# A change to a kernel

A Trainium2 kernel in raw Bass. Each change is traced through the code before it is run; then its result is given, and at the end why.

## The inputs

From the reference program:

~~~python
kernel_name = 'mk_pixart_seq_d4_seqx_r4_d05e4d'
~~~

The reference program's inputs, by name, type and shape:

~~~text
x: float32 [2, 1024, 256]
ctx_1024: float32 [2, 64, 256]
cond_1024: float32 [2, 256]
L0_xcond_Wq: float32 [256, 256]
L0_xcond_bq: float32 [256]
L0_xcond_Wkv: float32 [256, 512]
L0_xcond_bkv: float32 [512]
L0_xcond_Wp: float32 [256, 256]
L0_xcond_bp: float32 [256]
L0_xcond_Wss_q: float32 [256, 512]
L0_xcond_bss_q: float32 [512]
L0_xcond_Wss_kv: float32 [256, 512]
L0_xcond_bss_kv: float32 [512]
L1_xcond_ln_gamma: float32 [256]
L1_xcond_ln_beta: float32 [256]
L1_xcond_Wq: float32 [256, 256]
L1_xcond_Wk: float32 [256, 256]
L1_xcond_Wv: float32 [256, 256]
L1_xcond_router_W: float32 [768, 3]
L1_xcond_router_b: float32 [3]
L1_xcond_e_w1: float32 [3, 768, 512]
L1_xcond_e_b1: float32 [3, 512]
L1_xcond_e_w2: float32 [3, 512, 256]
L1_xcond_e_b2: float32 [3, 256]
L1_xcond_gate_w1: float32 [768, 256]
L1_xcond_gate_b1: float32 [256]
L1_xcond_gate_w2: float32 [256, 256]
L1_xcond_gate_b2: float32 [256]
L1_xcond_out_w: float32 [256, 256]
L1_xcond_out_b: float32 [256]
L2_xcond_W_mod: float32 [256, 1536]
L2_xcond_b_mod: float32 [1536]
L2_xcond_W_qkv: float32 [256, 768]
L2_xcond_b_qkv: float32 [768]
L2_xcond_W_proj: float32 [256, 256]
L2_xcond_b_proj: float32 [256]
L2_xcond_W_qc: float32 [256, 256]
L2_xcond_b_qc: float32 [256]
L2_xcond_W_kvc: float32 [256, 512]
L2_xcond_b_kvc: float32 [512]
L2_xcond_W_cproj: float32 [256, 256]
L2_xcond_b_cproj: float32 [256]
L2_xcond_W_mlp1: float32 [256, 1024]
L2_xcond_b_mlp1: float32 [1024]
L2_xcond_W_mlp2: float32 [1024, 256]
L2_xcond_b_mlp2: float32 [256]
L3_xcond_w_ada: float32 [256, 2304]
L3_xcond_b_ada: float32 [2304]
L3_xcond_w_qkv: float32 [256, 768]
L3_xcond_b_qkv: float32 [768]
L3_xcond_w_so: float32 [256, 256]
L3_xcond_b_so: float32 [256]
L3_xcond_w_q: float32 [256, 256]
L3_xcond_b_q: float32 [256]
L3_xcond_w_kv: float32 [256, 512]
L3_xcond_b_kv: float32 [512]
L3_xcond_w_co: float32 [256, 256]
L3_xcond_b_co: float32 [256]
L3_xcond_w_m1: float32 [256, 2048]
L3_xcond_b_m1: float32 [2048]
L3_xcond_w_m2: float32 [1024, 256]
L3_xcond_b_m2: float32 [256]
~~~

## The kernel

This version passes the check below. Parts that the changes do not touch are left out, as marked.

~~~python
from contextlib import ExitStack
import numpy as np
import concourse.bass as bass
import concourse.mybir as mybir
F32 = mybir.dt.float32
F32R = mybir.dt.float32r
ALU = mybir.AluOpType
ACT = mybir.ActivationFunctionType
X = mybir.AxisListType.X
P = 128
D = 256
KC = D // P
# ... lines 13 to 15 left out
NB = 2
# ... lines 17 to 21 left out
S = 64
SHIFT = 64
E = 3
RH = 512
MC = E * RH // P
# ... lines 27 to 73 left out
def build(nc, out, g):
    es = ExitStack()
    with es:
# ... lines 77 to 147 left out
        (wq0, wp0, w1, w2, wv2, wg1, wg2, wout, wqk2), e0 = weights(RA, [
            ("wq0", [P, KC, D]), ("wp0", [P, KC, D]), ("w1", [P, E, KC, RH]),
            ("w2", [P, MC, D]), ("wv2", [P, KC, D]), ("wg1", [P, KC, D]), ("wg2", [P, KC, D]), ("wout", [P, KC, D]),
# ... lines 151 to 203 left out
        w2p = [at("w2hi", [P, MC, D], F32R, RC1 + 12 * K1), at("w2lo", [P, MC, D], F32R, RA + 16 * K1)]
# ... lines 205 to 234 left out
        ps = es.enter_context(nc.psum_tensor("ps", [P, 8, 512], F32))
# ... lines 236 to 256 left out
        weight_hi, e_split, hs1_hi, hs1_lo, re_done = (sem(n) for n in ("weight_hi", "e_split", "hs1_hi", "hs1_lo", "re_done"))
# ... lines 258 to 317 left out
        def _(sp):
# ... lines 319 to 355 left out
            for b in range(B):
                sp.wait_ge(w2_done, b * 2 * MC + 2 * MC)
# ... lines 358 to 382 left out
        def _(pe):
# ... lines 384 to 492 left out
            for b in range(B):
                v_ctx, kw = v_ctx2[:, b, :, :, :], kw2[:, b, :, :]
                def keep_busy(bank, times):
                    for _ in range(times):
                        pe.matmul(ps[:, bank, :], filler[:, 0:P], filler[:, :], start=True, stop=True)
# ... lines 498 to 525 left out
                    for c in range(KC):
                        if sources[c + 1] is not None:
                            pe.wait_ge(*sources[c + 1])
                        for t in range(TB):
                            ins = pe.matmul(ps[:, bank + t // 2, t % 2 * D:(t % 2 + 1) * D], src[:, k, c, t * P:(t + 1) * P], w[:, c, :],
                                            start=False, stop=c == KC - 1 and t % 2 == 1)
                            if c == KC - 1 and t % 2:
                                ins.then_inc(y_turned, 1)
                def context_attention(i, norm, col, wq, step, w):
                    t0, h0, u0 = b * T + T // 2 * i, b * 2 * NB + NB * i, b * 2 * N_CU + N_CU * i
                    def token_scores(j):
                        if j % 2:
                            pe.wait_ge(cm_read, t0 + j)
                        for t in range(2 * j, 2 * j + 2):
                            for c in range(KC):
                                for r in range(4):
                                    rows, o = slice(32 * r, 32 * r + 32), t % 2 * D + c * P
                                    ins = pe.matmul(ps[:, 4 * (j // 2) + r, o:o + P], qT[rows, t // TB, c, t % TB * P:(t % TB + 1) * P],
                                                    kpair[rows, c, :, :].rearrange("p h s -> p (h s)"), start=True, stop=True)
                        ins.then_inc(cm_ready, 1)
                    def turn_maxima(k):
                        pe.wait_ge(cm_read, t0 + 2 * (k + 1))
                        for t in range(TB):
                            ins = pe.transpose(ps[:, 6 * k, t * P:(t + 1) * P], mxw[:, TB * k + t, :], ident[:, :])
                        ins.then_inc(cm_turned, 1)
                    def key_scores(u):
                        k, c = u // KC, u % KC
                        if u:
                            pe.wait_ge(cs_exp, 2 * (u0 + u))
                        else:
                            pe.wait_ge(maxT_ready, h0 + 1)
                        for r in range(4):
                            rows = slice(32 * r, 32 * r + 32)
                            pe.matmul(ps[:, r, :], kpair[rows, c, :, :].rearrange("p h s -> p (h s)"), qT[rows, k, c, :], start=True, stop=False)
                        if u == KC:
                            pe.wait_ge(maxT_ready, h0 + NB)
                        for r in range(4):
                            rows = slice(32 * r, 32 * r + 32)
                            ins = pe.matmul(ps[:, r, :], minus_max[rows, c, :], maxT[rows, k, :], start=False, stop=True)
                        ins.then_inc(cs_ready, 1)
                    def sums(u):
                        bank = (4, 6, 4, 0)[u]
                        pe.wait_ge(cs_exp, 2 * (u0 + u) + 2)
                        if u == 0:
                            pe.wait_ge(cm_read, t0 + T // 2)
                        if u == 2:
                            pe.wait_ge(co_ready, u0 + 1)
                        for r in range(4):
                            ins = pe.matmul(ps[32 * r:32 * r + 32, bank + 1, :], ones_pair[:, :], ctxT[:, u % 2, r, :], start=True, stop=True)
                        ins.then_inc(csum_done, 1)
                    def values(u):
                        bank = (4, 6, 4, 0)[u]
                        for r in range(4):
                            ins = pe.matmul(ps[32 * r:32 * r + 32, bank, :], v_ctx[:, i, 4 * (u % KC) + r, :], ctxT[:, u % 2, r, :], start=True, stop=True)
                        ins.then_inc(cpv_done, 1)
                    led = i == 0 and b > 0
                    if not led:
                        if i == 0:
                            pe.wait_ge(set_dve, 14)
                        if i == 1:
                            keep_busy(4, 5)
                        ln(norm, 0)
                        if i == 1:
                            keep_busy(4, 2)
                        if i == 0:
                            pe.wait_ge(wq_ld, 2 * 16)
                        query(i, 0, col, wq)
                        if i == 0:
                            pe.wait_ge(set_act, 7)
                        ln(norm, 1)
                    pe.wait_ge(qT_ready, b * 2 * N_Q + 2 * i + 1)
                    pe.wait_ge(kpair_ready, b * 2 + i + 1)
                    if led:
                        linear(6, wq, 0, hT[:, 1], (hT_ready, b * 2 * N_HT + 2 * (col + 1))).then_inc(q_done, 1)
                        pe.wait_ge(x_final, b * NB)
                        token_scores(0)
                    else:
                        token_scores(0)
                        linear(6, wq, 0, hT[:, 1], (hT_ready, b * 2 * N_HT + 2 * (col + 1))).then_inc(q_done, 1)
                        token_scores(1)
# ... lines 606 to 611 stand in the diff
                    key_scores(0)
                    token_scores(3)
                    key_scores(1)
                    sums(0)
                    turn_maxima(1)
                    values(0)
                    key_scores(2)
                    sums(1)
                    values(1)
                    key_scores(3)
                    sums(2)
                    values(2)
                    sums(3)
                    values(3)
                    row = (R_BP0, R_BCP)[i]
                    projection(row, 0, w, oT, 2, (None, (co_ready, u0 + 2), None))
                    projection(row, 1, w, oT, 4 + 2 * i, ((co_ready, u0 + 3 - i), (co_ready, u0 + 3), (co_ready, u0 + 4)))
                    keep_busy(6 * (1 - i), 5)
                    ln(step + 1, 0, bank=2 * i)
                context_attention(0, 0, 0, wq0, 0, wp0)
                pe.wait_ge(ra_ld, b * N_RA + N_RA)
                n0, j0 = b * 2 * MC, b * 2 * E
                def evidence_scores(k):
                    pe.wait_ge(hT_ready, b * 2 * N_HT + 2 * (2 + k + 1))
                    if k == 1:
                        pe.wait_ge(hs1_hi, b * NB + NB)
                    for t in range(TB):
                        for c in range(KC):
                            ins = pe.matmul(ps[:, 3 + k, t * (S + E):(t + 1) * (S + E)], hT[:, k, c, t * P:(t + 1) * P], kw[:, c, :],
                                            start=c == 0, stop=c == KC - 1)
                    ins.then_inc(p1s_done, 1)
                def gate_tokens(k):
                    for m in range(KC):
                        for c in range(KC):
                            ins = pe.matmul(ps[:, 6 - 4 * k + m, :], wg1[:, c, m * P:(m + 1) * P], hT[:, k, c, :], start=c == 0, stop=False)
                    ins.then_inc(g0_done, 1)
                def turn_evidence(k):
                    pe.wait_ge(p1_ready, b * NB + k + 1)
                    pe.sem_inc(passed, 1)
                    for t in range(TB):
                        ins = pe.transpose(ps[:, 2 + 3 * k, t * P:(t + 1) * P], p1[:, k, t, :, :].rearrange("p a s -> p (a s)"), ident[:, :])
                    ins.then_inc(p1_turned, 1)
                def through_evidence(bank, m, k):
                    pe.matmul(ps[:, bank, :], vw[:, m * P:(m + 1) * P], p1T[:, k, :], start=False, stop=False)
                    return pe.matmul(ps[:, bank, :], vw[0:S, m * P:(m + 1) * P], p1lo[:, k, :], start=False, stop=True)
                def logits(k, tiles=range(TB)):
                    pe.wait_ge(p1T_ready, b * NB + k + 1)
                    if k == 0:
                        pe.wait_ge(vw_ready, b + 1)
                    for t in tiles:
                        rows, cols = slice(t * P, (t + 1) * P), slice(MC * P + D, MC * P + D + E)
                        pe.matmul(ps[:, 2 + 3 * k, t * E:(t + 1) * E], p1T[:, k, rows].bitcast(F32), vw[:, cols].bitcast(F32), start=True, stop=False)
                        ins = pe.matmul(ps[:, 2 + 3 * k, t * E:(t + 1) * E], p1lo[:, k, rows].bitcast(F32), vw[0:S, cols].bitcast(F32), start=False, stop=True)
                        if t == TB - 1:
                            ins.then_inc(lg_done, 1)
                def gate_evidence(k):
                    for m in range(KC):
                        ins = through_evidence(6 - 4 * k + m, MC + m, k)
                    ins.then_inc(g1_done, 1)
                def turn_logits(k):
                    pe.wait_ge(lg_ready, b * NB + k + 1)
                    if k == 1:
                        pe.wait_ge(pbc_ready, j0 + 2)
                    pe.sem_inc(passed, 1)
                    for t in range(TB):
                        ins = pe.transpose(ps[0:E, 3, t * P:(t + 1) * P], lg[:, k, t, :], ident[:, :])
                    ins.then_inc(lg_turned, 1)
                def spread_probability(k, e):
                    pe.wait_ge(pT_made, b * NB + k + 1)
                    if e == 2:
                        pe.wait_ge(pbc_ready, j0 + E * k + 1)
                    elif k == 1:
                        pe.wait_ge(g1_ready, b * NB + 2)
                    pe.matmul(ps[:, 2 + e % 2, :], sel_r[:, e, :], pT[:, 0, :], start=True, stop=False)
                    pe.matmul(ps[:, 2 + e % 2, :], sel_r[:, e, :], pT[:, 1, :], start=False, stop=True).then_inc(pbc_done, 1)
                def gate_out(k):
                    pe.wait_ge(g1_ready, b * NB + k + 1)
                    if k == 0:
                        pe.wait_ge(pbc_ready, j0 + 2 * E)
                    else:
                        pe.wait_ge(gT_ready, b * NB + 1)
                    for m in range(KC):
                        ins = linear(2 + m, wg2, m, g1[k])
                    ins.then_inc(g2_done, 1)
                def routed_out(k):
                    pe.wait_ge(re_done, j0 + E * k + E)
                    if k == 0:
# ... lines 699 to 705 stand in the diff
                    if n >= 2:
                        pe.wait_ge(h1_act, n0 + n - 1)
                    cols = slice(m % 4 * P, (m % 4 + 1) * P)
# ... lines 709 to 714 stand in the diff
                        pe.matmul(ps[:, n % 2, :], w1p[0][:, m // 4, c, cols], hTlo[:, k, c, :], start=False, stop=False)
                def hidden_evidence(n):
                    through_evidence(n % 2, n % MC, n // MC).then_inc(h1_done, 1)
                def expert_out(n):
                    j, m = n // 4, n % MC
                    if n == 0:
                        pe.wait_ge(g1_ready, b * NB + 1)
                    elif n == 4:
                        pe.wait_ge(lg_ready, b * NB + NB)
                    elif n % 4 == 0:
                        pe.wait_ge(re_done, j0 + j - 1)
                    pe.wait_ge(h1_ready, n0 + n + 1)
                    for c in range(KC):
                        for i, (w_, part) in enumerate(((w2p[0], rhi[n % 4][:, :]), (w2p[1], rhi[n % 4][:, :]), (w2p[0], rlo[:, n % 4, :]))):
                            ins = pe.matmul(ps[:, 6 - 2 * (j % 2) + c, :], w_[:, m, c * P:(c + 1) * P], part,
                                            start=n % 4 == 0 and i == 0, stop=n % 4 == 3 and i == 2)
                    ins.then_inc(w2_done, 1)
# ... lines 732 to 763 stand in the diff
                    elif n == 7:
                        turn_logits(1)
                    elif n == 8:
                        pe.wait_ge(pT_made, b * NB + NB)
                        pe.wait_ge(pbc_ready, j0 + E)
                        gate_tokens(1)
                        gate_evidence(1)
                    elif n == 9:
                        spread_probability(1, 0)
                        spread_probability(1, 1)
                    elif n == 10:
                        spread_probability(1, 2)
                    elif n == 11:
                        gate_out(0)
                    elif n == 13:
                        gate_out(1)
                    elif n == 15:
                        routed_out(0)
                    elif n == 17:
                        residual(1, 0, bank=2, whole=True)
                    elif n == 20:
                        ln(2, 0, bank=2)
                def values(k):
                    pe.wait_ge(hT_ready, b * 2 * N_HT + 2 * (4 + k + 1))
                    for t in range(TB):
                        for c in range(KC):
                            ins = pe.matmul(ps[:, 4 * k + 2 + t // 2, t % 2 * D:(t % 2 + 1) * D], hT[:, k, c, t * P:(t + 1) * P],
                                            wv2[:, c, :], start=c == 0, stop=c == KC - 1)
                    ins.then_inc(v_done, 1)
                values(0)
                routed_out(1)
                linear(0, wqk2, 0, hT[:, 0]).then_inc(full_done, 1)
                residual(1, 1)
                pe.wait_ge(v_ready, b * NB + 1)
                linear(2, wqk2, KC, hT[:, 0]).then_inc(full_done, 1)
                keep_busy(6, 9)
                ln(2, 1)
                keep_busy(6, 4)
                uses, keys = [0], [0]
                entry_of = {}
                def take():
                    n = uses[0]
                    uses[0] += 1
                    if n >= 2:
                        pe.wait_ge(ring_read, b * N_RING + n - 1)
                    return 2 * (n % 2)
                def take_key():
                    n = keys[0]
                    keys[0] += 1
                    if n >= 3:
                        pe.wait_ge(st_read, b * N_KEY + n - 2)
                    return 4 + n % 3
                def full_step(j):
                    qk, k, c = j // 2 % 2, j // 4, j % 2
                    ins = pe.matmul(ps[:, 4 + 2 * qk + k, :], wqk2[:, c, (qk * KC + 1) * P:(qk * KC + 2) * P], hT[:, k, c, :], start=c == 0, stop=c == KC - 1)
                    if j in (5, 7):
                        ins.then_inc(full_done, 1)
                def query_scores(p, u):
                    e, t = 1 - u % 2, u // 2
                    r = slice(64 * e, 64 * e + 3 * HD)
                    bank = take()
                    for half in range(2):
                        ins = pe.matmul(ps[:, bank + half, :], qx[r, p % 4, t * P:(t + 1) * P], kx[r, p % 4, half * 512:(half + 1) * 512],
                                        start=True, stop=True)
                    ins.then_inc(ring_ready, 1)
                def turn_maxima(p):
                    bank = take_key()
                    pe.wait_ge(mt_ready, b * NP + p + 1)
                    pe.transpose(ps[0:4 * T, bank, 0:P], mhl[:, p % 2, :, :, :].rearrange("p e i t -> p (e i t)").bitcast(F32), ident[:, :]).then_inc(st_ready, 1)
                def key_scores(p, u, half):
                    kc, e = u // 2, u % 2
                    r = slice(64 * e, 64 * e + KA)
                    bank = take_key()
                    entry_of[2 * T * p + u] = keys[0]
                    pe.matmul(ps[:, bank, :], kx[r, p % 4, kc * P:(kc + 1) * P], qx[r, p % 4, half * 512:(half + 1) * 512],
                              start=True, stop=True).then_inc(st_ready, 1)
                def weigh_values(w, part):
                    p, kc = w // T, w % T
                    pe.wait_ge(st_read, b * N_KEY + entry_of[2 * w + 1])
                    if kc == 0 and part == 0 and p >= 1:
# ... lines 844 to 866 left out
                keep_busy(7, 7)
                for n in range(-LEAD, UNITS):
# ... lines 869 to 880 left out
                    if m >= 4 and n < 4:
                        keep_busy(4 if m < 2 * T else 7, 3 if n < 0 else 1)
# ... lines 883 to 939 left out
                keep_busy(0, 3)
# ... lines 941 to 971 left out
                def window_tokens(u, part):
# ... lines 973 to 985 left out
                    for r in (part, 2 + part):
                        rows = slice(32 * r, 32 * r + 32)
# ... lines 988 to 994 left out
                def window_scores(u):
# ... lines 996 to 1003 left out
                    for odd in range(2):
                        for r in range(4):
                            rows = slice(32 * r, 32 * r + 32)
                            pe.matmul(ps[:, 4 + r, odd * P:(odd + 1) * P], kp3[rows, k, odd, c, o:o + P], qT[rows, k, c, o:o + P], start=True, stop=False)
                        for r in range(4):
                            rows = slice(32 * r, 32 * r + 32)
# ... lines 1010 to 1125 left out
                def down(n):
# ... lines 1127 to 1132 left out
                    for j in range(KC):
                        cols = slice(j * P, (j + 1) * P)
                        for i, (w, part) in enumerate(((hi[:, cols], prod_hi), (w3b_lo[:, m, cols], prod_hi), (hi[:, cols], prod_lo))):
# ... lines 1136 to 1139 left out
                keep_busy(6, 10)
                projection(R_B_SA, 1, wso, oT, 4, (None, (wo_ready, u0 + N_UNIT), None))
                top_scores(2)
                keep_busy(6, 8)
                for t in range(TB):
                    if t:
                        top_scores(t + 2)
                        keep_busy(5, 4)
                        top_turn_outputs(t - 1)
                        keep_busy(5, 10)
                    top_turn(t)
                    top_values(t)
                    if t == 0:
                        keep_busy(6, 5)
                        ln(6, 1)
                        keep_busy(6, 4)
                        query(2, 1, 14, wq3)
                keep_busy(5, 4)
# ... lines 1158 to 1164 left out
                keep_busy(5, 8)
                ln(7, 0, 6)
                keep_busy(5, 8)
# ... lines 1168 to 1218 left out
        def _(act):
# ... lines 1220 to 1252 left out
            for e in range(E + 1):
                act.wait_ge(set_pe, 10 + e)
                for bb in range(B):
                    r = slice(S * bb, S * bb + S)
                    if e == 0:
                        act.activation(vw2[r, bb, MC * P + D:MC * P + D + E], ps[r, 7, D:D + E], ACT.Copy)
                        ins = act.activation(vw2[r, bb, MC * P:MC * P + D], ps[r, 7, 0:D], ACT.Copy)
# ... lines 1260 to 1263 left out
            for b in range(B):
                mod = mod2[:, b, :]
                def ln(i, k, cols, bank=None, b=b):
                    bank = 4 * k if bank is None else bank
                    act.wait_ge(ln_turned, b * 2 * N_LN + 2 * i + k + 1)
                    def evict(dst, c):
                        if cols is None:
                            return act.activation(dst, ps[:, bank + c, :], ACT.Copy)
                        table, scale, bias = cols
# ... lines 1273 to 1280 left out
                    if i == 1:
                        for c in range(KC):
                            ins = evict(high(c), c)
                        ins.then_inc(hs1_hi, 1)
# ... lines 1285 to 1294 left out
                def context_attention(i, norm, norm_cols, col, next_ln, cols):
# ... lines 1296 to 1318 left out
                    ln(next_ln, 0, cols, 2 * i)
# ... lines 1320 to 1329 left out
                def gate_hidden(k):
                    act.wait_ge(g1_done, b * NB + k + 1)
                    for m in range(KC):
                        ins = act.activation(g1[k][:, m, :], ps[:, 6 - 4 * k + m, :], ACT.Silu, bias=mod[:, M_HB + MC + m:M_HB + MC + m + 1])
# ... lines 1334 to 1339 left out
                n0 = b * NB * MC
# ... lines 1341 to 1343 left out
                for n in range(NB * MC):
                    m = n % MC
# ... lines 1346 to 1581 left out
        def _(dve):
# ... lines 1583 to 1615 left out
            def context_values(i, bank):
                for b in range(B):
                    for odd in range(2):
                        r = slice(S * odd, S * odd + S)
# ... lines 1620 to 1695 left out
            plus_biases(M_HB + MC, 2, E, 1, KC)
# ... lines 1697 to 1714 left out
            for b in range(B):
# ... lines 1716 to 1786 left out
                def tokens1_lo(k):
                    dve.wait_ge(hs1_hi, b * NB + k + 1)
# ... lines 1789 to 1807 left out
                n0, j0 = b * NB * MC, b * 2 * E
# ... lines 1809 to 1848 left out
                for n in range(NB * MC):
# ... lines 1850 to 1903 left out
                def low_part(qk, k):
                    dve.wait_ge(hi_ready, b * 6 + 2 * k + qk + 1)
                    col, r = (C_BQ2, C_BK2)[qk], slice(k * BLK, (k + 1) * BLK)
# ... lines 1907 to 2110 left out
        def _(pool):
# ... lines 2112 to 2120 left out
            for b in range(B):
# ... lines 2122 to 2137 left out
                for i, (parts, w, dims) in enumerate(((w1p, w1, "p e c n -> p (e c n)"), (w2p, w2, "p m n -> p (m n)"))):
                    hi, lo, whole = (t[(slice(None),) * len(t.shape)].rearrange(dims) for t in (parts[0], parts[1], w))
# ... lines 2140 to 2171 left out
                pool.wait_ge(h1_done, b * NB * MC + NB * MC)
                pool.wait_ge(w2_done, b * NB * MC + NB * MC)
# ... lines 2174 to 2301 left out
~~~

## The check

Each version is built for the chip and then run in the instruction-level simulator with its race detector on. The run must end, and the outputs must be finite and agree with the reference within bounds. A version can fail by a data race, a semaphore race, a deadlock, NaN or inf, wrong values, a read of memory that it has not written, or a refusal by the build. The simulator fills memory that was never written with NaN and refuses most reads of bytes that still belong to an earlier tile. The race detector takes semaphore waits and drains, with what follows from them, as order. Queue order serves between TensorE's matmuls and transposes, except in the row-tile case below; on another engine it does not order a compute instruction's write after an earlier compute instruction's read, whatever the distance. It also counts as data races, when nothing orders them, two engines on one PSUM bank and 32-partition quadrant, reads included; two matmuls from different row tiles of one tiling mode into one bank and quadrant; and two Pool instructions in which different Q7 cores both read or both write the same 16 partitions, the cores being counted from each operand's start partition. A wait on an engine's compute instruction covers its earlier compute instructions. Most reads of SBUF or PSUM bytes last written under another tensor's name are refused, padding included.

## Change 1, to the kernel above

~~~diff
--- before.py
+++ after.py
@@ -606,6 +606,7 @@
                     linear(7, wq, 1, hT[:, 1]).then_inc(q_done, 1)
                     if led:
                         token_scores(1)
+                        keep_busy(5, 9)
                     turn_maxima(0)
                     pe.wait_ge(qT_ready, b * 2 * N_Q + 2 * i + 2)
                     token_scores(2)
@@ -699,7 +700,7 @@
                         pe.wait_ge(gT_ready, b * NB + NB)
                     for m in range(KC):
                         linear(2 + 4 * k + m, wout, m, rT[k]).then_inc(y_done, 1)
-                def hidden_tokens(n):
+                def hidden_high(n):
                     k, m = n // MC, n % MC
                     if m == 0:
                         pe.wait_ge(hs1_hi, b * NB + k + 1)
@@ -709,6 +710,9 @@
                     for w_ in range(2):
                         for c in range(KC):
                             pe.matmul(ps[:, n % 2, :], w1p[w_][:, m // 4, c, cols], hs1[:, k, c, :], start=(w_, c) == (0, 0), stop=False)
+                def hidden_low(n):
+                    k, m = n // MC, n % MC
+                    cols = slice(m % 4 * P, (m % 4 + 1) * P)
                     if m == 0:
                         pe.wait_ge(hs1_lo, b * NB + k + 1)
                     for c in range(KC):
@@ -732,32 +736,39 @@
                 keep_busy(3, 4)
                 evidence_scores(0)
                 gate_tokens(0)
+                keep_busy(1, 4)
                 turn_evidence(0)
                 pe.wait_ge(e_split, b * 2 + 2)
-                hidden_tokens(0)
+                hidden_high(0)
+                hidden_high(1)
+                hidden_low(0)
                 pe.wait_ge(p1T_ready, b * NB + 1)
                 pe.wait_ge(vw_ready, b + 1)
                 gate_evidence(0)
                 hidden_evidence(0)
-                hidden_tokens(1)
+                hidden_low(1)
                 hidden_evidence(1)
                 ln(1, 1)
                 for n in range(2, 2 * MC + 2):
                     if n < 2 * MC:
-                        hidden_tokens(n)
+                        hidden_high(n)
+                        hidden_low(n)
                         if n == 2:
                             logits(0, (0, 1))
+                        elif n == 3:
+                            logits(0, (2, 3))
+                        elif n == 5:
+                            logits(1, (0, 1))
                         hidden_evidence(n)
                     expert_out(n - 2)
                     if n == 2:
-                        logits(0, (2, 3))
                         evidence_scores(1)
                     elif n == 4:
                         turn_evidence(1)
                         turn_logits(0)
                     elif n == 5:
                         spread_probability(0, 0)
-                        logits(1)
+                        logits(1, (2, 3))
                     elif n == 6:
                         spread_probability(0, 1)
                         spread_probability(0, 2)
~~~

### Trace

1. The hunks, in order.
   - 1a: `keep_busy(5, 9)` in the `led` branch of `context_attention`. It writes PSUM bank 5 and touches no semaphore.
   - 1b: `hidden_tokens` becomes `hidden_high`, with waits on `hs1_hi` and `h1_act`, bank `n % 2`.
   - 1c: `hidden_low` gets its own `k, m` and `cols`, the `hs1_lo` wait and the `hTlo` matmuls.
   - 1d: `keep_busy(1, 4)` after `gate_tokens(0)`, bank 1.
   - 1e: the first units run as high(0), high(1), low(0), evidence(0), low(1), evidence(1).
   - 1f: `logits(0, (2, 3))` moves from the end of n == 2 to the middle of n == 3. `logits(1, (0, 1))` moves to the middle of n == 5, and `logits(1, (2, 3))` stays where `logits(1)` stood. Banks 2 and 5, `lg_done`.

2. 1a: who last read bank 5? `led` means i == 0 and b > 0. Before the new matmuls the PE has waited for `qT_ready`, `kpair_ready`, `x_final >= b * NB`, the `hT_ready` condition handed to `linear(6, ...)`, and, inside `token_scores(1)`, `cm_read >= t0 + 1`. The default ln bank for k = 1 is `4 * k`, so banks 4 and 5 may have held the turned tokens. Their eviction produces `hT[:, 1]`, which `linear(6, ...)` and `linear(7, ...)` consume, so these readers come before. The previous batch's tail already puts `keep_busy(5, 8)` into this bank, and `x_final` follows its residual. The led ln and some tail lines are left out, so a further reader cannot be excluded, but none is printed.

3. 1a, after the filler: the next writer of bank 5 is `token_scores(2)`, with banks `4 * (2 // 2) + r` = 4 to 7 and `start=True`, on the same engine. The Trainium skill's TensorE page says matmuls start and complete in program order. The filler uses all 128 rows, so it is not another row tile of the 32-row mode. `linear(6)` and `linear(7)` use other banks. `token_scores(1)` uses banks 0 to 3, so no live score is overwritten.

4. 1d: does bank 1 still hold something for a reader? The last printed writer before it is `sums(3)` of context attention i = 1: `bank = 0`, so `ps[..., 1, :]`. Its reader normalises the output that `co_ready` announces. `projection(row, 1, ...)` waits up to `(co_ready, u0 + 4)`, the fourth and last unit, before this point. Later writers use banks 2 and 3 (projection 0 and ln 0), 6 and 7 (projection 1), and 0 (`keep_busy(6 * (1 - i), 5)` with i = 1). `evidence_scores(0)` takes bank 3 and `gate_tokens(0)` banks 6 and 7. Bank 1 is idle, and `hidden_high(1)` opens it afresh with `start=True`.

5. 1b and 1c: names and operands. `hidden_high` sets `k, m`, waits on `hs1_hi` when m == 0, waits on `h1_act` when n >= 2, and sets `cols`. `hidden_low` uses `m // 4`, `k`, `cols`, `n % 2` and `c`, all of them defined there. For n = 12, m = 0 and k = 1, so high waits for `b * NB + 2` of `hs1_hi` and low for the same of `hs1_lo`. For n = 1 no wait is needed in low, because low(0) waited on the queue just before. No wait was lost.

6. 1e: do two open groups disturb each other? The skill's PSUM page says that a starting matmul clears bits over its own 2 KiB bank only. High(0) opens bank 0 and high(1) opens bank 1. Low(0) and evidence(0) finish bank 0, then low(1) and evidence(1) finish bank 1. `gate_evidence(0)` adds into banks 6 and 7, opened by `gate_tokens(0)`. `h1_done` still rises in the order 0, 1. ScalarE reading bank 0 beside the PE in bank 1 meets no shared bank. Weights: `e_split >= b * 2 + 2` stands before high(0), and high(1) reads the same split weights. Correct sums.

7. 1f, k = 0: trip n = 2 now issues high(2), low(2), `logits(0, (0, 1))`, evidence(2), `expert_out(0)`, `evidence_scores(1)`. Trip n = 3 issues high(3), low(3), `logits(0, (2, 3))`, evidence(3), `expert_out(1)`. Does anything write bank 2 between the halves? `expert_out(0)` and `(1)` use banks 6 and 7, `evidence_scores(1)` bank 4, and the hidden units banks 0 and 1. Bank 2 is untouched. `lg_done` rises only at t == 3, before `turn_logits(0)` at n == 4 waits for `lg_ready`. New waits ahead of it are `h1_act >= n0 + 2` and the `evidence_scores(1)` waits. They rest on units 0 and 1 and on ln(1, 1), all issued earlier. Units 0 and 1 do not use logits.

8. 1f, k = 1: n = 4 ends with `turn_evidence(1)` into bank 5, which raises `p1_turned`. n = 5 issues high(5), low(5), `logits(1, (0, 1))`, evidence(5), `expert_out(3)`, `spread_probability(0, 0)`, `logits(1, (2, 3))`. The write into bank 5 waits `p1T_ready >= b * NB + 2`, which follows the eviction of those transposes. `expert_out(3)` has j = 0, so banks 6 and 7, and the spread writes bank 2. `expert_out(4)` is first in banks 4 and 5, at n = 6 after `lg_ready >= n_b + 2`. No overlap.

9. Can the earlier `p1T_ready` wait close a cycle? The PE now stands there before `h1_done` of unit 5, `w2_done` of unit 3 and `pbc_done` of the first spread. A cycle needs the eviction of p1T for k = 1 to wait, on its own queue or through other engines, for one of those. Its inputs, `p1_turned` and units up to 4, are all issued by then. The ScalarE and VectorE loop bodies that place the eviction are left out, so this cannot be settled from printed lines. None of them shows the cycle.

10. `lg_done` counts: one increment for each k, at t == 3, in the order k = 0 (n = 3), k = 1 (n = 5). Totals are unchanged, no wait value is altered, and no new semaphore appears. `keep_busy` operands match existing calls.

11. Forecast: the accesses close on waits that remain. The riskiest is the earlier `logits(1, (0, 1))` into bank 5, closed for data by `pe.wait_ge(p1T_ready, b * NB + k + 1)`. The residual doubt is a hang at that wait if the eviction is queued behind unit 5, then an unseen reader of bank 5 at the led filler. A pass is the likelier result.

Verdict before the run: it passes the check (chance of passing: 70 in 100).

### Result

The version failed with a data race.

~~~text
PsumBankConflict: PSUM bank conflict (core 0): PE WRITE(ps) and the earlier Activation READ(ps) both use PSUM bank 1, partitions 0-31, and nothing orders them: the earlier instruction is Activation instruction #67 and engine PE is only synchronized with Activation instructions through #65.
Prior Instruction I-9788 : ACT Activation out=[dt.float32r@hs1_174_set+512:[[2048, 128], [1, 512]]] in=[dt.float32@ps_set+512:[[4096, 128], [1, 512]], dt.float32@colT_64_set+71:[[128, 128], [1, 1]], dt.float32@colT_64_set+69:[[128, 128], [1, 1]], 0] func=ActivationFunctionType.Identity  update:S[hs1_hi]++1
Current Instruction I-711 :  PE Matmult out=[dt.float32@ps_set+512:[[4096, 128], [1, 512]]] in=[dt.float32r@filler_85_set:[[512, 128], [1, 512]], dt.float32r@filler_85_set:[[512, 128], [1, 128]]] start_tensor_calc=True stop_tensor_calc=True tile_size=(128, 128) tile_position=(0, 0) 
~~~

## Trying a fix

The message sets a PE matmul over `filler` into bank 1 against ScalarE's instruction #67, which reads bank 1 into `hs1` and raises `hs1_hi`; the PE is ordered only through #65. The context attention before the evidence part is `context_attention(0, 0, 0, wq0, 0, wp0)`, so i = 0, and it ends in `ln(step + 1, 0, bank=2 * i)`: norm 1, banks 0 and 1. Step 4 took i = 1. `evidence_scores(0)` waits `hT_ready`, but `evict(high(c), c)` still reads c = 1 from bank 1. The line at fault is `keep_busy(1, 4)`. The filler needs a bank without a pending reader. Bank 2 fits: it held projection 0, whose result ln(1, 0) likely depends on, and `turn_evidence(0)` overwrites it next. A wait on `hs1_hi` would cover #67, but not a possible unprinted VectorE read in `tokens1_lo`. `hidden_high(1)` already follows the `hs1_hi` wait in `hidden_high(0)`.

~~~diff
--- before.py
+++ after.py
@@ -737,5 +737,5 @@
                 evidence_scores(0)
                 gate_tokens(0)
-                keep_busy(1, 4)
+                keep_busy(2, 4)
                 turn_evidence(0)
                 pe.wait_ge(e_split, b * 2 + 2)
~~~

The filler no longer touches bank 1, and bank 2 holds nothing live between ln(1, 0) and the transposes of `turn_evidence(0)`. No count changes. Its last reader, the residual of projection 0, likely precedes the normalised tokens that the PE waited for. Faults that the first could hide remain: the led filler in bank 5, `hidden_high(1)` ahead of the `hs1_lo` wait, and the earlier `p1T_ready` wait at n = 5. A pass is likelier than not. Chance of passing: 72 in 100.

The patched version passed the check.

The run confirms that no unordered access remains once the filler leaves bank 1; on a chip the patched version was not run. The patch cures the fault without a new wait and gives up nothing printed: only the filler's bank changes. That bank 2's last reader precedes ln(1, 0), and that VectorE might read bank 1 in `tokens1_lo`, were guesses at left-out lines; the pass shows that bank 2's last reader is ordered before the filler.

## Why change 1 failed

The rule is in the check: two engines on one PSUM bank and quadrant need an order, and an order through an earlier ScalarE instruction does not cover a later one.

Before the change nothing wrote bank 1 between ln(1, 0) and `hidden_tokens(1)`. That call came after `hidden_tokens(0)`, which waits for `hs1_hi` at m == 0, and this increment is carried by the second eviction, the read of bank 1 itself.

A chip is exposed too: the Trainium skill's PSUM page says a TensorE write meeting a ScalarE read on one bank and quadrant raises `PSUM_COLLISION`, and the read mostly returns wrong data. An early filler would also overwrite tokens not yet evicted. How often the two overlap on a chip: not run.

The trace in hindsight. Step 4 failed: it placed ln 0 in "banks 2 and 3" by taking i = 1, and so gave `sums(3)` as "The last printed writer before it". With i = 0, projection 1 starts in bank 4 and the closing filler is `keep_busy(6, 5)`. "Bank 1 is idle" was therefore false. The ScalarE line `ln(next_ln, 0, cols, 2 * i)` with `ins.then_inc(hs1_hi, 1)` showed the reader, and the `hs1_hi` wait in `hidden_high` showed what the filler had been put ahead of.

Step 8's `n_b` is no name in the code; the wait is `b * NB + NB`. Trip n = 4 ends with `turn_logits(0)` in bank 3, not with `turn_evidence(1)` as step 8 says; this does not touch bank 5. The hang weighed in step 9 did not occur in the patched version, which keeps the same logits placement. Step 11's claim that the accesses close falls with step 4.

To carry over. When a filler matmul is added in a PSUM bank, substitute the actual call arguments to find that bank's last writer and every engine that reads what it wrote, and check that each of those reads is ordered before the filler, not only before a later matmul.
